# Attention layer: mask add and row maximum of the scores fused into one vector instruction per head, and the vector engine's main loop unrolled

A Trainium2 kernel in raw Bass, reviewed for correctness before it was run.

## The reference

~~~python
import numpy as np
import jax
import jax.numpy as jnp
def _softmax(x, axis=-1):
    return jax.nn.softmax(x, axis=axis)
def _gelu(x):
    return jax.nn.gelu(x, approximate=True)
def _silu(x):
    return jax.nn.silu(x)
def _sigmoid(x):
    return jax.nn.sigmoid(x)
def _layernorm(x, axis=-1, eps=1e-05):
    m = jnp.mean(x, axis=axis, keepdims=True)
    v = jnp.var(x, axis=axis, keepdims=True)
    return (x - m) / jnp.sqrt(v + eps)
def _scatter_add(tgt, idx, src, axis=0):
    return tgt.at[idx].add(src)
def _segment_sum(src, seg, n):
    return jax.ops.segment_sum(src, seg, n)
kernel_name = 'mk_adj_preln_d4_adj_r2_c3cbf2'
def setup_inputs(seed: int=0):
    np.random.seed(seed)
    _w = jnp.asarray
    def _rec_inputs():
        import jax
        import jax.numpy as jnp
        _gk = jax.random.key(seed)
        x = 7.22e-05 + 1 * jax.random.normal(jax.random.fold_in(_gk, 1), (64, 128, 256), jnp.float32)
        _w = (1.0 + jnp.arange(128, dtype=jnp.float32)) ** (-0.5)
        _w = _w / _w.mean()
        _pij = jnp.clip(0.125 * _w[:, None] * _w[None, :], 0.0, 1.0)
        _a = jax.random.uniform(jax.random.fold_in(_gk, 2), (128, 128)) < _pij
        _af = _a.astype(jnp.float32)
        adj = _af
        return (x, adj)
    x, adj = _rec_inputs()
    def _L0_gnn_setup():
        import jax, jax.numpy as jnp
        import numpy as np
        B, N, D = (8, 1024, 256)
        key = jax.random.key(seed)
        k1, k2, k3, k4, k5 = jax.random.split(key, 5)
        neuron_states = jax.random.normal(k1, (B, N, D), dtype=jnp.float32)
        adjacency = jax.random.randint(k2, (N, N), 0, 2).astype(jnp.float32)
        scale = 1.0 / np.sqrt(D)
        Wq = jax.random.normal(k3, (D, D), dtype=jnp.float32) * scale
        Wk = jax.random.normal(k4, (D, D), dtype=jnp.float32) * scale
        Wv = jax.random.normal(k5, (D, D), dtype=jnp.float32) * scale
        return {'neuron_states': neuron_states, 'adjacency': adjacency, 'Wq': Wq, 'Wk': Wk, 'Wv': Wv}
    _L0_gnn_all = _L0_gnn_setup()
    _L0_gnn_in = {k: v for k, v in _L0_gnn_all.items() if k in ('Wq', 'Wk', 'Wv')}
    del _L0_gnn_all
    def _L1_gnn_setup():
        import jax, jax.numpy as jnp
        import numpy as np
        ALPHA = 0.2
        key = jax.random.key(seed)
        k0, k1, k2, k3 = jax.random.split(key, 4)
        B, N, C, F = (64, 512, 256, 256)
        x = jax.random.normal(k0, (B, N, C), dtype=jnp.float32)
        W = jax.random.normal(k1, (C, F), dtype=jnp.float32) * (1.414 / np.sqrt(C + F))
        a = jax.random.normal(k2, (2 * F, 1), dtype=jnp.float32) * (1.414 / np.sqrt(2 * F + 1))
        beta = jnp.ones((1,), dtype=jnp.float32)
        mask = (jax.random.uniform(k3, (N, N)) < 0.3).astype(jnp.float32)
        return {'x': x, 'W': W, 'a': a, 'beta': beta, 'mask': mask}
    _L1_gnn_all = _L1_gnn_setup()
    _L1_gnn_in = {k: v for k, v in _L1_gnn_all.items() if k in ('W', 'a', 'beta')}
    del _L1_gnn_all
    def _L2_gnn_setup():
        import jax, jax.numpy as jnp
        import numpy as np
        B, N, F_IN, F_OUT = (16, 1024, 256, 256)
        key = jax.random.key(seed)
        k1, k2, k3 = jax.random.split(key, 3)
        x = jax.random.normal(k1, (B, N, F_IN), dtype=jnp.float32)
        adj = jax.random.uniform(k2, (N, N), dtype=jnp.float32)
        bound = np.sqrt(6.0 / F_OUT)
        weight = jax.random.uniform(k3, (F_IN, F_OUT), dtype=jnp.float32, minval=-bound, maxval=bound)
        bias = jnp.zeros((F_OUT,), dtype=jnp.float32)
        return {'x': x, 'adj': adj, 'weight': weight, 'bias': bias}
    _L2_gnn_all = _L2_gnn_setup()
    _L2_gnn_in = {k: v for k, v in _L2_gnn_all.items() if k in ('weight', 'bias')}
    del _L2_gnn_all
    def _L3_gnn_setup():
        import jax, jax.numpy as jnp
        import numpy as np
        B, N, D, H = (4, 1024, 256, 8)
        HD = D // H
        key = jax.random.key(seed)
        ks = jax.random.split(key, 10)
        x = jax.random.normal(ks[0], (B, N, D), dtype=jnp.float32)
        adj = (jax.random.uniform(ks[1], (N, N)) < 0.1).astype(jnp.float32)
        s = 1.0 / np.sqrt(D)
        Wq = jax.random.normal(ks[2], (D, D), dtype=jnp.float32) * s
        Wk = jax.random.normal(ks[3], (D, D), dtype=jnp.float32) * s
        Wv = jax.random.normal(ks[4], (D, D), dtype=jnp.float32) * s
        Wo = jax.random.normal(ks[5], (D, D), dtype=jnp.float32) * s
        bq = jnp.zeros((D,), jnp.float32)
        bk = jnp.zeros((D,), jnp.float32)
        bv = jnp.zeros((D,), jnp.float32)
        bo = jnp.zeros((D,), jnp.float32)
        return {'x': x, 'adj': adj, 'Wq': Wq, 'bq': bq, 'Wk': Wk, 'bk': bk, 'Wv': Wv, 'bv': bv, 'Wo': Wo, 'bo': bo}
    _L3_gnn_all = _L3_gnn_setup()
    _L3_gnn_in = {k: v for k, v in _L3_gnn_all.items() if k in ('Wq', 'bq', 'Wk', 'bk', 'Wv', 'bv', 'Wo', 'bo')}
    del _L3_gnn_all
    return {'x': x, 'adj': adj, 'L0_gnn_Wq': _L0_gnn_in['Wq'], 'L0_gnn_Wk': _L0_gnn_in['Wk'], 'L0_gnn_Wv': _L0_gnn_in['Wv'], 'L1_gnn_W': _L1_gnn_in['W'], 'L1_gnn_a': _L1_gnn_in['a'], 'L1_gnn_beta': _L1_gnn_in['beta'], 'L2_gnn_weight': _L2_gnn_in['weight'], 'L2_gnn_bias': _L2_gnn_in['bias'], 'L3_gnn_Wq': _L3_gnn_in['Wq'], 'L3_gnn_bq': _L3_gnn_in['bq'], 'L3_gnn_Wk': _L3_gnn_in['Wk'], 'L3_gnn_bk': _L3_gnn_in['bk'], 'L3_gnn_Wv': _L3_gnn_in['Wv'], 'L3_gnn_bv': _L3_gnn_in['bv'], 'L3_gnn_Wo': _L3_gnn_in['Wo'], 'L3_gnn_bo': _L3_gnn_in['bo']}
def reference(x, adj, L0_gnn_Wq, L0_gnn_Wk, L0_gnn_Wv, L1_gnn_W, L1_gnn_a, L1_gnn_beta, L2_gnn_weight, L2_gnn_bias, L3_gnn_Wq, L3_gnn_bq, L3_gnn_Wk, L3_gnn_bk, L3_gnn_Wv, L3_gnn_bv, L3_gnn_Wo, L3_gnn_bo):
    import jax
    import jax.numpy as jnp
    def _L0_gnn_ref(neuron_states, adjacency, Wq, Wk, Wv):
        import jax, jax.numpy as jnp
        import numpy as np
        B, N, D = (8, 1024, 256)
        q = jnp.einsum('bnd,ed->bne', neuron_states, Wq)
        k = jnp.einsum('bnd,ed->bne', neuron_states, Wk)
        v = jnp.einsum('bnd,ed->bne', neuron_states, Wv)
        rel = jnp.einsum('bnd,bmd->bnm', q, k)
        rel = adjacency.T[None, :, :] * rel
        rel = rel / jnp.linalg.norm(rel, axis=2, keepdims=True)
        return jnp.einsum('bnm,bmd->bnd', rel, v)
    def _L1_gnn_ref(x, W, a, beta, mask):
        import jax, jax.numpy as jnp
        import numpy as np
        ALPHA = 0.2
        F_ = W.shape[1]
        h = jnp.einsum('bnc,cf->bnf', x, W)
        a1, a2 = (a[:F_, 0], a[F_:, 0])
        s1 = jnp.einsum('bnf,f->bn', h, a1)
        s2 = jnp.einsum('bnf,f->bn', h, a2)
        e = jax.nn.leaky_relu(s1[:, :, None] + s2[:, None, :], negative_slope=ALPHA)
        e = e * mask[None, :, :]
        att = jax.nn.softmax(e, axis=2)
        h_prime = jnp.einsum('bij,bjf->bif', att, h)
        return jax.nn.elu(h_prime + beta * h)
    def _L2_gnn_ref(x, adj, weight, bias):
        import jax, jax.numpy as jnp
        import numpy as np
        B, N, F_IN, F_OUT = (16, 1024, 256, 256)
        deg = adj.sum(axis=1)
        deg_inv_sqrt = jnp.where(deg > 0, jax.lax.rsqrt(deg), 0.0)
        norm_adj = adj * deg_inv_sqrt[:, None] * deg_inv_sqrt[None, :]
        support = jnp.einsum('bni,io->bno', x, weight)
        output = jnp.einsum('nm,bmo->bno', norm_adj, support)
        return output + bias
    def _L3_gnn_ref(x, adj, Wq, bq, Wk, bk, Wv, bv, Wo, bo):
        import jax, jax.numpy as jnp
        import numpy as np
        B, N, D, H = (4, 1024, 256, 8)
        HD = D // H
        b, n, d = x.shape
        q = (x @ Wq + bq).reshape(b, n, H, HD)
        k = (x @ Wk + bk).reshape(b, n, H, HD)
        v = (x @ Wv + bv).reshape(b, n, H, HD)
        scores = jnp.einsum('bqhd,bkhd->bhqk', q, k) / jnp.sqrt(jnp.float32(HD))
        scores = scores + (1.0 - adj)[None, None, :, :] * -1000000000.0
        attn = jax.nn.softmax(scores, axis=-1)
        out = jnp.einsum('bhqk,bkhd->bqhd', attn, v).reshape(b, n, d)
        return out @ Wo + bo
    h = jnp.maximum(_layernorm(x, axis=-1), 0.0)
    x = x + _L0_gnn_ref(h, adj, L0_gnn_Wq, L0_gnn_Wk, L0_gnn_Wv)
    h = jnp.maximum(_layernorm(x, axis=-1), 0.0)
    x = x + _L1_gnn_ref(h, L1_gnn_W, L1_gnn_a, L1_gnn_beta, adj)
    h = jnp.maximum(_layernorm(x, axis=-1), 0.0)
    x = x + _L2_gnn_ref(h, adj, L2_gnn_weight, L2_gnn_bias)
    h = jnp.maximum(_layernorm(x, axis=-1), 0.0)
    x = x + _L3_gnn_ref(h, adj, L3_gnn_Wq, L3_gnn_bq, L3_gnn_Wk, L3_gnn_bk, L3_gnn_Wv, L3_gnn_bv, L3_gnn_Wo, L3_gnn_bo)
    return x
_drawn_inputs = setup_inputs
def setup_inputs(seed=0):
    import zlib
    import numpy as np
    out = dict(_drawn_inputs(seed))
    spreads = {'L2_gnn_bias': (0.0, 0.1),
     'L3_gnn_bq': (0.0, 0.8),
     'L3_gnn_bk': (0.0, 0.8),
     'L3_gnn_bv': (0.0, 0.1),
     'L3_gnn_bo': (0.0, 0.1)}
    factors = {'L1_gnn_a': 6.414}
    for name, (base, spread) in spreads.items():
        noise = np.random.default_rng([zlib.crc32(name.encode()), seed]).standard_normal(out[name].shape)
        drawn = base * np.exp(spread * noise) if base else spread * noise
        out[name] = jnp.asarray(drawn.astype(out[name].dtype))
    for name, factor in factors.items():
        out[name] = (out[name] * factor).astype(out[name].dtype)
    return out
~~~

## The kernel before

This version passed the check below.

Parts that the change does not touch are left out, as marked.

~~~python
from contextlib import ExitStack
import numpy as np
import concourse.bass as bass
from concourse import mybir
F32 = mybir.dt.float32
F32R = mybir.dt.float32r
ALU = mybir.AluOpType
ACT = mybir.ActivationFunctionType
AX_X = mybir.AxisListType.X
def gnn_stack_kernel(nc, x, adj, w):
    GRAPHS, N, D = x.shape
    PAIRS = GRAPHS // 2
    C = D // 128
    HEADS = 8
    HD = D // HEADS
    R = 128 // HD
    EPS = 1e-5
    ALPHA = 0.2
    QSCALE = float(HD) ** -0.5
    out = w["out"]
    assert N == 128 and C == 2 and HD == 32 and GRAPHS % 2 == 0
    with ExitStack() as ctx:
        def sb(name, shape, dt=F32):
            return ctx.enter_context(nc.sbuf_tensor(name, shape, dt))
        def sem(name):
            return ctx.enter_context(nc.semaphore(name))
        bank = [ctx.enter_context(nc.psum_tensor(f"bank{i}", [128, 512], F32)) for i in range(8)]
# ... lines 28 to 38 left out
        rows = sb("rows", [128, 3, D])
        mbias = sb("mbias", [128, N])
        wq3 = [sb(f"wq3_{k}", [128, C, D], F32R) for k in range(2)]
        wk3 = [sb(f"wk3_{k}", [128, C, D], F32R) for k in range(2)]
# ... lines 43 to 67 left out
        rnorm = sb("rnorm", [128, 2])
        wide = [sb(f"wide{g}", [128, HEADS, N]) for g in range(2)]
        prob = [sb(f"prob{g}", [128, HEADS, N]) for g in range(2)]
        probT = sb("probT", [128, HEADS, N])
# ... lines 72 to 74 left out
        adj_pair = adj_sb[:, :].unsqueeze(1).to_broadcast([128, 2, N])
        mbias_pair = mbias[:, :].unsqueeze(1).to_broadcast([128, 2, N])
        def x_of(p, g):
            return xs[:, bass.ds(2 * p + g, 1), :].rearrange("p a d -> p (a d)")
        def x_pair(p):
            return xs[:, bass.ds(2 * p, 2), :]
        def since(n):
            return max(n, 0) if isinstance(n, int) else n
        def moments(dve, p, dve_step, b=0):
            for g in range(2):
# ... lines 85 to 92 left out
        def root_argument(dve, p, dve_step, stats_ready, b=0):
            dve.wait_ge(dve_step, 2 * p + 2)
            nc.vector.tensor_scalar(nmean[:, b, :], mv[:, b, :, 0], -1.0, None, ALU.mult)
            nc.vector.tensor_scalar(vare[:, b, :], mv[:, b, :, 1], EPS, None, ALU.add).then_inc(stats_ready, 1)
        def layer_norm_stats(dve, p, dve_step, stats_ready, b=0):
            moments(dve, p, dve_step, b)
# ... lines 99 to 133 left out
        FIRST = 4
        HT, MM, WV, W1, WA, AT = bank[0], bank[7], bank[3], bank[4], bank[5], bank[6]
        raw = [sb(f"raw{k}", [128, C, D]) for k in range(5)]
        with ExitStack() as cctx:
            def tmp(name, shape):
                return cctx.enter_context(nc.sbuf_tensor(name, shape, F32))
# ... lines 140 to 145 left out
            def as_chunks(ps):
                return ps[:, :].rearrange("p (c n) -> p c n", c=C)
            with nc.Block() as block:
                @block.sync
                def _(sp):
# ... lines 151 to 154 left out
                    sp.dma_start(w1[:, :, 0:D], chunks(w["L1_gnn_W"])).then_inc(v1_loaded, 16)
                    with nc.allow_non_contiguous_dma("columns of small vectors"):
                        sp.dma_start(a12[:, :, :].rearrange("p k c -> p (k c)"),
                                     w["L1_gnn_a"].rearrange("(k p) o -> p (k o)", p=128)).then_inc(v1_loaded, 16)
# ... lines 159 to 201 left out
                def _(dve):
# ... lines 203 to 209 left out
                    dve.wait_ge(adj_loaded, 16)
                    nc.vector.tensor_reduce(deg[:, 0:1], adj_sb[:, :], AX_X, ALU.add).then_inc(deg_step, 1)
                    dve.wait_ge(deg_step, 1)
                    nc.vector.tensor_scalar(deg[:, 1:2], deg[:, 0:1], 0.0, None, ALU.is_gt)
                    nc.vector.tensor_scalar(deg[:, 2:3], deg[:, 0:1], float(np.finfo(np.float32).tiny), None,
                                            ALU.max).then_inc(deg_step, 1)
                    dve.wait_ge(c_high, 1)
                    nc.vector.tensor_tensor(m_qk[1][:, :, :], as_chunks(MM), m_qk[0][:, :, :].bitcast(F32), ALU.subtract)
                    dve.wait_ge(high_ready, 1)
                    nc.vector.scalar_tensor_tensor(hT_low, HT[:, :], 0.0, hT_high.bitcast(F32), ALU.max,
                                                   ALU.subtract).then_inc(low_ready, 1)
                    dve.wait_ge(x_second, 16)
                    layer_norm_stats(dve, 1, dstep, stats_ready)
                    dve.wait_ge(deg_root, 1)
                    nc.vector.tensor_tensor(deg[:, 3:4], deg[:, 1:2], deg[:, 4:5], ALU.mult).then_inc(deg_step, 1)
                    nc.vector.tensor_scalar(mbias[:, :], adj_sb[:, :], -1.0, 1e9, ALU.add, ALU.mult)
                    dve.wait_ge(deg_step, 3)
                    nc.vector.tensor_scalar(adjn[:, :], adj_sb[:, :], deg[:, 3:4], None, ALU.mult).then_inc(adjn_ready, 1)
                    dve.wait_ge(turned, 2)
                    nc.vector.tensor_copy(w1T[:, :, :], as_chunks(W1)).then_inc(w1T_ready, 1)
# ... lines 230 to 237 left out
                    dve.wait_ge(adjT_done, 1)
                    nc.vector.tensor_scalar(nadjT[:, :], AT[:, 0:N], deg[:, 3:4], None, ALU.mult)
                    dve.wait_ge(rows_loaded, 96)
                    nc.vector.tensor_scalar(bq[:, :], bq[:, :], QSCALE, None, ALU.mult)
                    dve.wait_ge(c_ones, 1)
                    dve.wait_ge(wa_done, 1)
                    nc.vector.tensor_copy(w1[:, :, D:D + 1], WA[:, 0:2 * C:2].unsqueeze(2))
                    for c in range(C):
                        ins = nc.vector.tensor_scalar(wa2[:, c, :], ones[:, :], WA[:, 2 * c + 1:2 * c + 2], None, ALU.mult)
                    ins.then_inc(c_low, 1)
                    dve.wait_ge(c_low, 1)
                @block.scalar
                def _(act):
# ... lines 251 to 254 left out
                    act.dma_start(beta[:, :], w["L1_gnn_beta"].rearrange("(o n) -> o n", o=1).to_broadcast([128, 1])).then_inc(rows_loaded, 16)
                    with nc.allow_non_contiguous_dma("columns of small vectors"):
                        act.dma_start(bq[:, :], w["L3_gnn_bq"].rearrange("(c p) -> p c", p=128)).then_inc(rows_loaded, 16)
                        act.dma_start(bk[:, :], w["L3_gnn_bk"].rearrange("(c p) -> p c", p=128)).then_inc(rows_loaded, 16)
# ... lines 259 to 275 left out
        def relu_norm(act, p, b, dst, shift_ready):
            act.wait_ge(shift_ready, p + 1)
            for g in range(2):
                ins = nc.scalar.activation(dst[:, g, :], x_of(p, g), ACT.Relu, bias=shift[:, b, g:g + 1],
                                           scale=rstd[:, b, g:g + 1])
            return ins
        def gather_nodes(pe, ps, p, src, xn_ready):
            pe.wait_ge(xn_ready, p + 1)
            for c in range(C):
                for g in range(2):
                    ins = nc.tensor.matmul(ps[:, (2 * c + g) * N:(2 * c + g + 1) * N],
                                           src[:, g, c * 128:(c + 1) * 128], nadjT[:, :], start=True, stop=True)
            return ins
        def node_product(ps_g, weight, g):
# ... lines 290 to 292 left out
        PARTS = ((0, 0), (0, 1), (1, 0))
# ... lines 294 to 306 left out
        HT, TT, VV, RR, NO, OO = bank[0:6]
        with nc.Block() as block:
            @block.sync
            def _(sp):
                sp.dma_start(xs[:, 2 * FIRST:2 * FIRST + 2, :],
                             x[2 * FIRST:2 * FIRST + 2, :, :].rearrange("g n d -> n g d")).then_inc(x_loaded, 16)
                with sp.Fori(FIRST + 1, PAIRS) as p:
                    sp.wait_ge(x_loaded, 16 * (p - FIRST))
                    sp.dma_start(x_pair(p), x[bass.ds(2 * p, 2), :, :].rearrange("g n d -> n g d")).then_inc(x_loaded, 16)
            @block.tensor
            def _(pe):
# ... lines 318 to 338 left out
                def outputs(p):
                    pe.wait_ge(relsq_ready, p + 1)
                    pe.wait_ge(x_done, since(p))
                    for g in range(2):
                        nc.tensor.matmul(NO[:, g:g + 1], relsq[:, g, :], ones[:, 0:1], start=True, stop=True)
                    pe.wait_ge(v_ready, p + 1)
                    pe.wait_ge(relm_low, p + 1)
# ... lines 346 to 361 left out
                step(2)
                with pe.Fori(1, PAIRS // 2 - 1) as j:
                    step(2 * j + 1)
                    step(2 * j + 2)
# ... lines 366 to 373 left out
            def _(act):
# ... lines 375 to 401 left out
                def step(p):
# ... lines 403 to 406 left out
                    relation_high(p)
                with act.Fori(0, PAIRS // 2 - 1) as j:
                    step(2 * j + 1)
                    step(2 * j + 2)
# ... lines 411 to 420 left out
            def _(pool):
# ... lines 422 to 435 left out
                def step(p):
# ... lines 437 to 439 left out
                    inverse_root(pool, p + 3, stats_ready, rstd_ready)
                with pool.Fori(0, PAIRS // 2 - 2) as j:
                    step(2 * j + 1)
                    step(2 * j + 2)
# ... lines 444 to 450 left out
            def _(dve):
# ... lines 452 to 462 left out
                def low_part(p):
                    dve.wait_ge(high_ready, p + 1)
                    nc.vector.scalar_tensor_tensor(hT_low, HT[:, :], 0.0, hT_high.bitcast(F32), ALU.max,
                                                   ALU.subtract).then_inc(low_ready, 1)
                def mask(p):
# ... lines 468 to 479 left out
                def update(p):
                    dve.wait_ge(rn_ready, p + 1)
                    for g in range(2):
                        ins = nc.vector.scalar_tensor_tensor(x_of(p, g), OO[:, g * D:(g + 1) * D], rnorm[:, g:g + 1],
                                                             x_of(p, g), ALU.mult, ALU.add)
                    ins.then_inc(x_done, 1)
                for k, parts in enumerate((w2, wq3, wk3, wv3, wo3)):
# ... lines 487 to 493 left out
                def step(p):
# ... lines 495 to 500 left out
                    update(p - 1)
                with dve.Fori(0, PAIRS // 2 - 2) as j:
                    step(2 * j + 1)
                    step(2 * j + 2)
# ... lines 505 to 520 left out
            h_done, val_ready, e_done = sem("l1_h_done"), sem("l1_val_ready"), sem("l1_e_done")
            e_ready, em_ready, nmax_ready = sem("l1_e_ready"), sem("l1_em_ready"), sem("l1_nmax_ready")
            prob_ready, pt_done, pt_ready, att_done = sem("l1_prob_ready"), sem("l1_pt_done"), sem("l1_pt_ready"), sem("l1_att_done")
            l1_pt_ready = pt_ready
# ... lines 525 to 529 left out
            HT, HG, PT, EE, UU = bank[0], (bank[1], bank[2]), bank[3], bank[4], bank[5]
            valb = [val, val1]
            bh = [wide[b][:, 0:4, :].rearrange("p a n -> p (a n)").rearrange("p (g d) -> p g d", g=2) for b in range(2)]
            u_sb = wide[0][:, 4:8, :].rearrange("p a n -> p (a n)")
            umin = wide[1][:, 4:8, :].rearrange("p a n -> p (a n)")
            eu = prob[0][:, 0:4, :].rearrange("p a n -> p (a n)")
            elu = prob[0][:, 4:8, :].rearrange("p a n -> p (a n)")
            e_sb, em, p1, p1T = (prob[1][:, 2 * k:2 * k + 2, :] for k in range(4))
            el = tT[:, 1, :, :]
            nmax, rsum, rinv = small[:, 0:2], small[:, 2:4], small[:, 4:6]
            @block.tensor
            def _(pe):
# ... lines 542 to 562 left out
                def attend(p, b):
                    pe.wait_ge(pt_ready, p + 1)
                    pe.wait_ge(u_ready, since(p))
                    for g in range(2):
                        ins = nc.tensor.matmul(UU[:, g * D:(g + 1) * D], p1T[:, g, :], valb[b][:, g, 0:D], start=True, stop=True)
                    ins.then_inc(att_done, 1)
                def step(p, b, first=False, last=False, before=None):
                    product(p)
                    if not first:
                        turn_prob(p - 1)
                    if before is not None:
                        pe.wait_ge(before, PAIRS)
                    spread(p)
# ... lines 576 to 579 left out
                    if not first:
                        attend(p - 1, 1 - b)
                step(0, 0, first=True, before=l0_x_done)
                step(1, 1)
                with pe.Fori(0, PAIRS // 4 - 1) as j:
                    for i in range(4):
                        step(4 * j + 2 + i, i % 2)
                step(PAIRS - 2, 0)
                step(PAIRS - 1, 1, last=True)
                turn_prob(PAIRS - 1)
                pe.wait_ge(val_ready, PAIRS)
# ... lines 591 to 593 left out
            def _(act):
# ... lines 595 to 616 left out
                def softmax_exp(p):
                    act.wait_ge(nmax_ready, p + 1)
                    act.wait_ge(pt_done, since(p))
                    act.wait_ge(rinv_ready, since(p))
                    for g in range(2):
                        ins = nc.scalar.activation(p1[:, g, :], em[:, g, :], ACT.Exp, bias=nmax[:, g:g + 1],
                                                   accum_out=rsum[:, g:g + 1])
                    ins.then_inc(prob_ready, 1)
                def elu_exp(p):
                    act.wait_ge(umin_ready, p + 1)
                    act.wait_ge(elu_ready, since(p))
                    nc.scalar.activation(eu, umin, ACT.Exp).then_inc(eu_ready, 1)
                def step(p, b, lag=2, last=False, norms=True):
                    copy_h(p, b)
                    if lag >= 2:
# ... lines 632 to 646 left out
                step(3, 1)
                with act.Fori(1, PAIRS // 4 - 1) as j:
                    for i in range(4):
                        step(4 * j + i, i % 2)
                step(PAIRS - 4, 0)
                step(PAIRS - 3, 1)
                step(PAIRS - 2, 0, norms=False)
                step(PAIRS - 1, 1, last=True, norms=False)
                elu_exp(PAIRS - 2)
                act.wait_ge(l2_yt_done, 1)
# ... lines 657 to 662 left out
            def _(pool):
                def beta_h(p, b):
                    pool.wait_ge(val_ready, p + 1)
                    pool.wait_ge(u_ready, since(p - 1))
                    nc.gpsimd.tensor_tensor(bh[b], valb[b][:, :, 0:D], beta[:, :].unsqueeze(2).to_broadcast([128, 2, D]), ALU.mult).then_inc(bh_ready, 1)
                def add(p):
                    pool.wait_ge(elu_ready, p + 1)
                    nc.gpsimd.tensor_tensor(x_pair(p), x_pair(p), elu.rearrange("p (g d) -> p g d", g=2),
                                            ALU.add).then_inc(x_done, 1)
                def step(p, b, lag=2, norms=True):
                    beta_h(p, b)
                    if norms:
# ... lines 675 to 677 left out
                    if lag >= 2:
                        add(p - 2)
                step(0, 0, lag=0)
                step(1, 1, lag=1)
                step(2, 0)
                step(3, 1)
                with pool.Fori(1, PAIRS // 4 - 1) as j:
                    for i in range(4):
                        step(4 * j + i, i % 2)
                for p in range(PAIRS - 4, PAIRS):
                    step(p, p % 2, norms=p + 3 < PAIRS)
                add(PAIRS - 2)
                add(PAIRS - 1)
            @block.vector
            def _(dve):
# ... lines 693 to 697 left out
                def elu_max(p):
                    dve.wait_ge(eu_ready, p + 1)
                    dve.wait_ge(x_done, since(p))
                    nc.vector.scalar_tensor_tensor(elu, eu, -1.0, u_sb, ALU.add, ALU.max).then_inc(elu_ready, 1)
                def leaky(p):
                    dve.wait_ge(e_ready, p + 1)
                    nc.vector.scalar_tensor_tensor(el, e_sb, ALPHA, e_sb, ALU.mult, ALU.max).then_inc(leaky_ready, 1)
                def mask(p):
                    dve.wait_ge(leaky_ready, p + 1)
                    dve.wait_ge(prob_ready, since(p))
                    nc.vector.tensor_tensor(em, el, adj_pair, ALU.mult).then_inc(em_ready, 1)
                def maximum(p):
                    dve.wait_ge(em_ready, p + 1)
                    nc.vector.tensor_reduce(nmax, em, AX_X, ALU.max, negate=True).then_inc(nmax_ready, 1)
                def gather(p, b):
                    dve.wait_ge(att_done, p + 1)
# ... lines 714 to 716 left out
                    for g in range(2):
                        ins = nc.vector.scalar_tensor_tensor(u_sb[:, g * D:(g + 1) * D], UU[:, g * D:(g + 1) * D],
                                                             rinv[:, g:g + 1], bh[b][:, g, :], ALU.mult, ALU.add)
                    ins.then_inc(u_ready, 1)
                    dve.wait_ge(u_ready, p + 1)
                    dve.wait_ge(eu_ready, since(p))
                    nc.vector.tensor_scalar(umin, u_sb, 0.0, None, ALU.min).then_inc(umin_ready, 1)
                def step(p, b, lag=2, norms=True, last=False):
                    if lag >= 2:
                        gather(p - 2, b)
# ... lines 727 to 748 left out
                step(3, 1)
                with dve.Fori(1, PAIRS // 4 - 1) as j:
                    for i in range(4):
                        step(4 * j + i, i % 2)
# ... lines 753 to 769 left out
            YT, OO, TQ = bank[0:2], bank[2:4], bank[7]
            xnb = [xn, xn2]
            @block.tensor
            def _(pe):
# ... lines 774 to 785 left out
                for p in range(1, 4):
                    if p > 1:
                        gather(p, p % 2)
                    outputs(p - 1, (p - 1) % 2)
                with pe.Fori(1, PAIRS // 4) as j:
                    for i in range(4):
                        gather(4 * j + i, i % 2)
# ... lines 793 to 797 left out
            def _(act):
# ... lines 799 to 805 left out
                normalise(3, 1)
                with act.Fori(0, PAIRS // 4 - 1) as j:
                    for i in range(4):
                        copy_high(4 * j + 2 + i, i % 2)
# ... lines 810 to 815 left out
            def _(pool):
                def add_bias(p):
                    pool.wait_ge(xn_ready, p + 1)
                    nc.gpsimd.tensor_tensor(x_pair(p), x_pair(p), rows[:, 0:1, :].to_broadcast([128, 2, D]),
                                            ALU.add).then_inc(bias_done, 1)
                add_bias(0)
                root_and_shift(pool, 3, stats_ready, rstd_ready, shift_ready, 1)
                add_bias(1)
                with pool.Fori(1, PAIRS // 4) as j:
                    for i in range(4):
                        root_and_shift(pool, 4 * j + i, stats_ready, rstd_ready, shift_ready, i % 2)
# ... lines 827 to 832 left out
            def _(dve):
# ... lines 834 to 836 left out
                def update(p, b):
                    dve.wait_ge(out_done, p + 1)
                    dve.wait_ge(bias_done, p + 1)
                    nc.vector.tensor_tensor(x_pair(p), OO[b][:, :].rearrange("p (g d) -> p g d", g=2), x_pair(p),
                                            ALU.add).then_inc(x_done, 1)
                def step(p, b, first=False, norms=True):
                    if norms:
                        dve.wait_ge(xn_ready, p + 2)
# ... lines 845 to 851 left out
                    if norms:
                        root_argument(dve, p + 3, dstep, stats_ready, 1 - b)
                step(0, 0, first=True)
                dve.wait_ge(l1_x_done, PAIRS)
                step(1, 1, first=True)
                step(2, 0)
                step(3, 1)
                with dve.Fori(1, PAIRS // 4 - 1) as j:
                    for i in range(4):
                        step(4 * j + i, i % 2)
# ... lines 862 to 873 left out
                dve.wait_ge(l3_high_ready, 1)
                nc.vector.scalar_tensor_tensor(hT_low, TQ[:, :], 0.0, hT_high.bitcast(F32), ALU.max,
                                               ALU.subtract).then_inc(l3_low_ready, 1)
                update(PAIRS - 2, 0)
# ... lines 878 to 880 left out
            q_done, q_ready, k_done, k_ready = sem("l3_q_done"), sem("l3_q_ready"), sem("l3_k_done"), sem("l3_k_ready")
            v_done, v_ready, s_done, s_masked = sem("l3_v_done"), sem("l3_v_ready"), sem("l3_s_done"), sem("l3_s_masked")
            high_ready, low_ready, o_high_ready = l3_high_ready, l3_low_ready, sem("l3_o_high_ready")
            nmax_ready, exp_done, rinv_ready = sem("l3_nmax_ready"), sem("l3_exp_done"), sem("l3_rinv_ready")
            prob_ready, pt_done, pt_ready = sem("l3_prob_ready"), sem("l3_pt_done"), sem("l3_pt_ready")
            o_done, o_ready, y_done, x_done = sem("l3_o_done"), sem("l3_o_ready"), sem("l3_y_done"), sem("l3_x_done")
            stats_ready, rstd_ready = l3_stats_ready, l3_rstd_ready
            bias_done, stored = sem("l3_bias_done"), sem("l3_stored")
            SS, PT, OT, TQ = bank[0:4], bank[4:6], bank[6], bank[7]
            VV, YY = PT
            KK = SS[3]
            nmax = [small[:, 8 * g:8 * g + 8] for g in range(2)]
            rsum = [small[:, 24 + 8 * g:32 + 8 * g] for g in range(2)]
            rinv = [small[:, 40 + 8 * g:48 + 8 * g] for g in range(2)]
            @block.tensor
            def _(pe):
# ... lines 897 to 903 left out
                def project_k(p):
                    pe.wait_ge(s_masked, 2 * R * p)
                    feature_product(KK, wk3).then_inc(k_done, 1)
                def project_v(t, g):
                    pe.wait_ge(pt_ready, since(2 * t - 3))
                    node_split_product(VV[:, 0:D], wv3, g).then_inc(v_done, 1)
                def scores(t, g):
                    for r in range(R):
                        pe.wait_ge(s_masked, since(R * t + r + 1 - R))
                        for c in range(C):
                            rows_r = slice(HD * r, HD * (r + 1))
                            ins = nc.tensor.matmul(SS[r][:, c * N:(c + 1) * N], qT[rows_r, c, g, :], kT[rows_r, c, g, :],
                                                   start=True, stop=True)
                        ins.then_inc(s_done, 1)
                def turn_prob(t, g, half, values=None, outputs=None):
                    pe.wait_ge(prob_ready, 2 * t + half + 1)
                    if half == 0:
                        pe.wait_ge(v_ready, values)
                    if outputs is not None:
                        pe.wait_ge(x_done, outputs)
                    for k in range(4):
                        ins = nc.tensor.transpose(PT[half][:, k * N:(k + 1) * N], prob[g][:, 4 * half + k, :], ident[:, :])
                    ins.then_inc(pt_done, 1)
                def attend(t, g):
                    pe.wait_ge(o_ready, since(t))
                    for half in range(2):
                        pe.wait_ge(pt_ready, 2 * t + half + 1)
                        for r in range(2 * half, 2 * half + 2):
                            for c in range(C):
                                h = c * R + r
                                ins = nc.tensor.matmul(OT[HD * r:HD * (r + 1), c * N:(c + 1) * N],
                                                       val[:, g, HD * h:HD * (h + 1)], probT[:, r * C + c, :], start=True, stop=True)
                    ins.then_inc(o_done, 1)
                def project_o(p):
# ... lines 938 to 971 left out
                project_k(0)
                pair(0, first=True)
                pair(1)
                with pe.Fori(2, PAIRS - 1) as p:
                    pair(p)
                pair(PAIRS - 1, last=True)
                turn_prob(2 * PAIRS - 1, 1, 0, values=2 * PAIRS)
                turn_prob(2 * PAIRS - 1, 1, 1)
# ... lines 980 to 982 left out
            def _(act):
# ... lines 984 to 987 left out
                def copy_q(p):
                    act.wait_ge(q_done, p + 1)
                    for c in range(C):
                        ins = nc.scalar.activation(qT[:, c, :, :].rearrange("p g n -> p (g n)"), TQ[:, c * 2 * N:(c + 1) * 2 * N],
                                                   ACT.Identity, bias=bq[:, c:c + 1], scale=QSCALE)
                    ins.then_inc(q_ready, 1)
                def exponentials(t, g, half, start=0, end=4):
                    act.wait_ge(nmax_ready, 2 * t + half + 1)
                    for k in range(4 * half + start, 4 * half + end):
                        ins = nc.scalar.activation(prob[g][:, k, :], wide[g][:, k, :], ACT.Exp, bias=nmax[g][:, k:k + 1],
                                                   accum_out=rsum[g][:, k:k + 1])
                    if end == 4:
                        ins.then_inc(exp_done, 1)
                def copy_pT(t, half):
                    act.wait_ge(pt_done, 2 * t + half + 1)
                    act.wait_ge(o_done, since(t))
                    nc.scalar.copy(probT[:, 4 * half:4 * half + 4, :].rearrange("p r n -> p (r n)"),
                                   PT[half][:, :]).then_inc(pt_ready, 1)
                def copy_o(t, g):
                    act.wait_ge(o_done, t + 1)
# ... lines 1008 to 1020 left out
                    copy_pT(2 * p, 0)
                    exponentials(2 * p + 1, 1, 0, start=2)
                    if not last:
                        copy_q(p + 1)
                    copy_pT(2 * p, 1)
                    exponentials(2 * p + 1, 1, 1)
                    copy_o(2 * p, 0)
                copy_q(0)
                pair(0, first=True)
                with act.Fori(1, PAIRS - 1) as p:
                    pair(p)
                pair(PAIRS - 1, last=True)
                copy_pT(2 * PAIRS - 1, 0)
                copy_pT(2 * PAIRS - 1, 1)
                copy_o(2 * PAIRS - 1, 1)
            @block.gpsimd
            def _(pool):
                def add_bias(p):
                    pool.wait_ge(xn_ready, p + 1)
                    nc.gpsimd.tensor_tensor(x_pair(p), x_pair(p), rows[:, 2:3, :].to_broadcast([128, 2, D]),
                                            ALU.add).then_inc(bias_done, 1)
                def divide(t, g, half):
                    pool.wait_ge(rinv_ready, 2 * t + half + 1)
                    heads = slice(4 * half, 4 * half + 4)
                    nc.gpsimd.tensor_tensor(prob[g][:, heads, :], prob[g][:, heads, :],
                                            rinv[g][:, heads].unsqueeze(2).to_broadcast([128, 4, N]),
                                            ALU.mult).then_inc(prob_ready, 1)
                def pair(p, norms=True, first=False):
                    if not first:
                        add_bias(p)
                    divide(2 * p, 0, 0)
                    divide(2 * p, 0, 1)
                    if first:
                        inverse_root(pool, 2, stats_ready, rstd_ready)
                    divide(2 * p + 1, 1, 0)
                    if norms:
                        inverse_root(pool, p + 3, stats_ready, rstd_ready)
                    divide(2 * p + 1, 1, 1)
                pair(0, first=True)
                add_bias(0)
                with pool.Fori(1, PAIRS - 3) as p:
                    pair(p)
                for p in range(PAIRS - 3, PAIRS):
                    pair(p, norms=False)
            @block.vector
            def _(dve):
                def normalise(p):
                    dve.wait_ge(rstd_ready, p + 1)
                    dve.wait_ge(tr_done, since(p))
                    for g in range(2):
                        ins = nc.vector.tensor_scalar(xn[:, g, :], x_of(p, g), mv[:, 0, g, 0:1], rstd[:, 0, g:g + 1],
                                                      ALU.subtract, ALU.mult)
                    ins.then_inc(xn_ready, 1)
                def copy_k(p):
                    dve.wait_ge(k_done, p + 1)
                    for c in range(C):
                        ins = nc.vector.tensor_scalar(kT[:, c, :, :].rearrange("p g n -> p (g n)"), KK[:, c * 2 * N:(c + 1) * 2 * N],
                                                      bk[:, c:c + 1], None, ALU.add)
                    ins.then_inc(k_ready, 1)
                def copy_v(t, g):
                    dve.wait_ge(v_done, t + 1)
                    nc.vector.tensor_tensor(val[:, g, 0:D], VV[:, 0:D], rows[:, 1, :], ALU.add).then_inc(v_ready, 1)
                def mask_max(t, g, half):
                    for r in range(2 * half, 2 * half + 2):
                        dve.wait_ge(s_done, R * t + r + 1)
                        nc.vector.tensor_tensor(wide[g][:, r * C:(r + 1) * C, :],
                                                SS[r][:, 0:C * N].rearrange("p (c n) -> p c n", c=C),
                                                mbias_pair, ALU.add).then_inc(s_masked, 1)
                    dve.wait_ge(s_masked, R * t + 2 * half + 2)
                    nc.vector.tensor_reduce(nmax[g][:, 4 * half:4 * half + 4], wide[g][:, 4 * half:4 * half + 4, :],
                                            AX_X, ALU.max, negate=True).then_inc(nmax_ready, 1)
                def inverse(t, g, half):
                    dve.wait_ge(exp_done, 2 * t + half + 1)
                    nc.vector.reciprocal(rinv[g][:, 4 * half:4 * half + 4],
                                         rsum[g][:, 4 * half:4 * half + 4]).then_inc(rinv_ready, 1)
                def low_h(p):
                    dve.wait_ge(high_ready, p + 1)
                    nc.vector.scalar_tensor_tensor(hT_low, TQ[:, :], 0.0, hT_high.bitcast(F32), ALU.max,
                                                   ALU.subtract).then_inc(low_ready, 1)
                def low_o(t, g):
                    dve.wait_ge(o_high_ready, t + 1)
                    nc.vector.tensor_tensor(oTs[1][:, g, :, :], OT[:, 0:D].rearrange("p (c n) -> p c n", c=C),
                                            oTs[0][:, g, :, :].bitcast(F32), ALU.subtract).then_inc(o_ready, 1)
                def update(p):
                    dve.wait_ge(y_done, p + 1)
                    dve.wait_ge(bias_done, p + 1)
                    nc.vector.tensor_tensor(x_pair(p), YY[:, :].rearrange("p (g d) -> p g d", g=2), x_pair(p),
                                            ALU.add).then_inc(x_done, 1)
                def pair(p, first=False, last=False, norms=True, normal=True):
                    mask_max(2 * p, 0, 0)
                    mask_max(2 * p, 0, 1)
                    if not first:
                        low_o(2 * p - 1, 1)
                    copy_v(2 * p + 1, 1)
                    inverse(2 * p, 0, 0)
                    mask_max(2 * p + 1, 1, 0)
                    if not last:
                        low_h(p + 1)
                    inverse(2 * p, 0, 1)
                    if first:
                        layer_norm_stats(dve, 2, dstep, stats_ready)
                    if not first:
                        update(p - 1)
                    mask_max(2 * p + 1, 1, 1)
                    inverse(2 * p + 1, 1, 0)
                    if normal:
                        normalise(p + 2)
                    if norms:
                        moments(dve, p + 3, dstep)
                    if not last:
                        copy_k(p + 1)
                    if norms:
                        mean_variance(dve, p + 3, dstep)
                        root_argument(dve, p + 3, dstep, stats_ready)
                    if not last:
                        copy_v(2 * p + 2, 0)
                    inverse(2 * p + 1, 1, 1)
                    low_o(2 * p, 0)
                copy_v(0, 0)
                normalise(1)
                copy_k(0)
                pair(0, first=True)
                with dve.Fori(1, PAIRS - 3) as p:
                    pair(p)
                pair(PAIRS - 3, norms=False)
                pair(PAIRS - 2, norms=False, normal=False)
                pair(PAIRS - 1, last=True, norms=False, normal=False)
                low_o(2 * PAIRS - 1, 1)
                update(PAIRS - 1)
            @block.sync
            def _(sp):
                with sp.Fori(0, PAIRS) as p:
                    sp.wait_ge(x_done, 1)
                    sp.wait_ge(x_done, p + 1)
                    sp.dma_start(out[bass.ds(2 * p, 2), :, :].rearrange("g n d -> n g d"), x_pair(p)).then_inc(stored, 16)
                sp.wait_ge(stored, 16 * PAIRS)
_INS = ["x", "adj", "L0_gnn_Wq", "L0_gnn_Wk", "L0_gnn_Wv", "L1_gnn_W", "L1_gnn_a", "L1_gnn_beta", "L2_gnn_weight",
        "L2_gnn_bias", "L3_gnn_Wq", "L3_gnn_bq", "L3_gnn_Wk", "L3_gnn_bk", "L3_gnn_Wv", "L3_gnn_bv", "L3_gnn_Wo", "L3_gnn_bo"]
def kernel(**inputs):
    import numpy as _np
    import concourse.bacc as _bacc
    from concourse import mybir as _mybir
    from concourse.bass_utils import run_bass_kernel_spmd as _run
    nc = _bacc.Bacc("TRN2", target_bir_lowering=False, num_devices=1)
    arrays, aps = {}, {}
    for name in _INS:
        a = _np.ascontiguousarray(inputs[name])
        arrays[f"in_{name}_dram"] = a
        aps[name] = nc.dram_tensor(f"in_{name}_dram", a.shape, _mybir.dt.from_np(a.dtype), kind="ExternalInput").ap()
    aps["out"] = nc.dram_tensor("out_0_dram", inputs["x"].shape, _mybir.dt.from_np(_np.dtype("float32")),
                                kind="ExternalOutput").ap()
    gnn_stack_kernel(nc, aps["x"], aps["adj"], aps)
    r = _run(nc, [arrays], core_ids=[0])
    return r.results[0]["out_0_dram"]
~~~

## The change

The last layer's `mask_max` added the adjacency mask to two heads of scores at a time, then ran a separate reduction for the negated row maximum. The new version makes one `tensor_tensor_reduce` per head that reads the scores from PSUM, adds `mbias`, writes `wide` and leaves the negated maximum in `nmax` through its accumulator output. The aim is to drop the 1x `tensor_reduce` pass and the vector engine's wait on its own `s_masked`. The vector engine's loop over pairs becomes a Python loop, so that its trips are unrolled.

~~~diff
--- before.py
+++ after.py
@@ -1082,14 +1082,15 @@
                     nc.vector.tensor_tensor(val[:, g, 0:D], VV[:, 0:D], rows[:, 1, :], ALU.add).then_inc(v_ready, 1)
                 def mask_max(t, g, half):
                     for r in range(2 * half, 2 * half + 2):
                         dve.wait_ge(s_done, R * t + r + 1)
-                        nc.vector.tensor_tensor(wide[g][:, r * C:(r + 1) * C, :],
-                                                SS[r][:, 0:C * N].rearrange("p (c n) -> p c n", c=C),
-                                                mbias_pair, ALU.add).then_inc(s_masked, 1)
-                    dve.wait_ge(s_masked, R * t + 2 * half + 2)
-                    nc.vector.tensor_reduce(nmax[g][:, 4 * half:4 * half + 4], wide[g][:, 4 * half:4 * half + 4, :],
-                                            AX_X, ALU.max, negate=True).then_inc(nmax_ready, 1)
+                        for c in range(C):
+                            k = r * C + c
+                            ins = nc.vector.tensor_tensor_reduce(out=wide[g][:, k, :], in0=SS[r][:, c * N:(c + 1) * N],
+                                                                 in1=mbias[:, :], scale=-1.0, scalar=3e38, op0=ALU.add, op1=ALU.min,
+                                                                 accum_out=nmax[g][:, k:k + 1])
+                        ins.then_inc(s_masked, 1)
+                    ins2 = None
                 def inverse(t, g, half):
                     dve.wait_ge(exp_done, 2 * t + half + 1)
                     nc.vector.reciprocal(rinv[g][:, 4 * half:4 * half + 4],
                                          rsum[g][:, 4 * half:4 * half + 4]).then_inc(rinv_ready, 1)
@@ -1139,9 +1140,9 @@
                 copy_v(0, 0)
                 normalise(1)
                 copy_k(0)
                 pair(0, first=True)
-                with dve.Fori(1, PAIRS - 3) as p:
+                for p in range(1, PAIRS - 3):
                     pair(p)
                 pair(PAIRS - 3, norms=False)
                 pair(PAIRS - 2, norms=False, normal=False)
                 pair(PAIRS - 1, last=True, norms=False, normal=False)
~~~

## The check

The check is the build for the chip, then a run in the instruction-level simulator with its race detector on. The run must end, and the outputs must be finite and agree with the reference within bounds. The ways it can end:

A. it passes
B. a data race: two accesses to the same memory (SBUF, PSUM or DRAM) that nothing orders, a PSUM bank conflict among them
C. a semaphore race: a wait that different increments can meet, or an increment or clear that is not ordered with a wait and can change what the wait sees
D. deadlock or hang: instructions wait on each other for ever, whether the build finds the cycle, the simulator stops, or the run times out
E. NaN or inf turns up in an output or on the way
F. wrong values: finite, but they differ from the reference by more than the check allows
G. a read of memory that was never written or still holds another tile's data, or an access out of bounds
H. the build refuses the kernel: no space, an operand or instruction that the hardware rules do not allow, or a check of the builder such as low-precision accumulation
I. the chip stops the program with an error

## The review, before the run

**Semaphore counts (highest risk).** The change touches two semaphores of the last block, and PAIRS is 32, so t runs 0..63.

- `s_masked`: the old code incremented it once per r. The new code does `ins.then_inc(s_masked, 1)` after the c loop, also once per r. That is 4 per t and 256 in all. `scores` waits for `R * t + r + 1 - R` and `project_k` for `2 * R * p`, so both still match. The increment sits on the second head's instruction, behind the first on an in-order queue. The same `for ...: ins = ...; ins.then_inc` form is used throughout the version that passed.
- `nmax_ready`: the removed `tensor_reduce` carried `.then_inc(nmax_ready, 1)`, and the new body has nothing in its place. It ends in `ins2 = None`. In this block the name is bound to `sem("l3_nmax_ready")`, a fresh semaphore. The second layer's `l1_nmax_ready` is another one, so its increments do not help.
- The consumer is unchanged: `act.wait_ge(nmax_ready, 2 * t + half + 1)` in `exponentials`. It needs 1 for t=0, half=0 and 128 by the end. The count stays at 0.

**Consequence, engine by engine.** ScalarE stops at its first `exponentials` call in `pair(0, first=True)`. No `exp_done` is issued. VectorE runs `mask_max(0, 0, 0)`, `mask_max(0, 0, 1)` and `copy_v(1, 1)`, then stops in `inverse(0, 0, 0)` at `dve.wait_ge(exp_done, 1)`. GpSimd's `divide(0, 0, 0)` waits on `rinv_ready`, TensorE's `turn_prob` on `prob_ready`, and SP's first store on `x_done`. None can move. This is the unsatisfiable semaphore wait that the Trainium skill's "Debugging Trainium Hangs" lists first among the causes of a kernel hang.

**Buffers.**
- `wide[g]`: VectorE writes and ScalarE reads. The write for the next t follows `inverse` waits on `exp_done`, as before. Safe.
- `nmax[g]`: column k = r*C + c covers 0..7, with the same layout that `exponentials` reads. Its only read order was `nmax_ready`, which is now missing, but the reader blocks instead of racing.
- `SS[r]`: PE overwrites it only after `s_masked`, which follows both reads. Safe.
- The dropped self-wait on `s_masked` protected the `tensor_reduce` that read `wide`. That reader is gone, so nothing needs the wait.

**Shapes and operands.** `wide[g][:, k, :]`, `SS[r][:, c*N:(c+1)*N]` and `mbias[:, :]` are all [128, 128] fp32. Only one tensor input is in PSUM, which the Trainium skill's "PSUM — Partial Sum Buffer" allows for VectorE. The immediate 3e38 fits in fp32. Whether the builder takes `tensor_tensor_reduce` with add and min is not shown by any other call in the visible code, so a refusal is the main rival outcome.

**Unrolled loop.** `range(1, PAIRS - 3)` covers the same trips as the `Fori`. `since(p)` accepts ints, and the other engines keep their own loops. Safe.

**Numerics, behind the hang.** `scale=-1.0` with `op1=ALU.min` gives min(-(s+m)), the wanted negated maximum, if the scale acts before the reduction. If the scaled value is also what lands in `wide`, then `wide` holds -(s+m). `exponentials` still computes exp(wide + nmax) with no negative scale, and a masked entry would give exp(about 1e9), which is inf. The run cannot get far enough to show it.

**Least trusted place:** the end of `mask_max`, where `nmax_ready` lost its only increment.

Chances: A 1, B 2, C 1, D 67, E 2, F 2, G 1, H 23, I 1.

Forecast: D.

## The result

The version deadlocked.

~~~text
DeadlockException: Deadlock detected!
simulate(): machine quiescent with 32 timeline(s) still parked — deadlock:
  core 0 I-3058: parked on SemWait { wait: SyncWait { sync_type: semaphore, id: 204, ant_name: Some("l3_prob_ready"), wait_mode: sem_ge_imm, wait_value: Some(1), wait_reg: None }, receive_overhead_ns: 12 }
  core 0 I-3568: parked on DeviceAcquire { device: Engine { engine: Activation, component: WAIT_STAGE }, role: OTHER, parts: DeviceParts { mask: 65535, mode: 0 } }
  core 0 I-3568: parked on SemWait { wait: SyncWait { sync_type: semaphore, id: 201, ant_name: Some("l3_nmax_ready"), wait_mode: sem_ge_imm, wait_value: Some(1), wait_reg: None }, receive_overhead_ns: 8 }
  core 0 I-3570: parked on DeviceAcquire { device: Engine { engine: Activation, component: WAIT_STAGE }, role: OTHER, parts: DeviceParts { mask: 65535, mode: 0 } }
  core 0 I-3571: parked on DeviceAcquire { device: Engine { engine: Activation, component: WAIT_STAGE }, role: OTHER, parts: DeviceParts { mask: 65535, mode: 0 } }
  core 0 I-3572: parked on DeviceAcquire { device: Engine { engine: Activation, component: WAIT_STAGE }, role: OTHER, parts: DeviceParts { mask: 65535, mode: 0 } }
  core 0 I-3574: parked on DeviceAcquire { device: Engine { engine: Activation, component: WAIT_STAGE }, role: OTHER, parts: DeviceParts { mask: 65535, mode: 0 } }
  core 0 I-3733: parked on SemWait { wait: SyncWait { sync_type: semaphore, id: 203, ant_name: Some("l3_rinv_ready"), wait_mode: sem_ge_imm, wait_value: Some(1), wait_reg: None }, receive_overhead_ns: 35 }
  core 0 I-3735: parked on DeviceAcquire { device: Engine { engine: Pool, component: WAIT_STAGE }, role: OTHER, parts: DeviceParts { mask: 65535, mode: 0 } }
  core 0 I-3737: parked on DeviceAcquire { device: Engine { engine: Pool, component: WAIT_STAGE }, role: OTHER, parts: DeviceParts { mask: 65535, mode: 0 } }
  core 0 I-3739: parked on DeviceAcquire { device: Engine { engine: Pool, component: WAIT_STAGE }, role: OTHER, parts: DeviceParts { mask: 65535, mode: 0 } }
  core 0 I-3741: parked on DeviceAcquire { device: Engine { engine: Pool, component: WAIT_STAGE }, role: OTHER, parts: DeviceParts { mask: 65535, mode: 0 } }
  core 0 I-3743: parked on DeviceAcquire { device: Engine { engine: Pool, component: WAIT_STAGE }, role: OTHER, parts: DeviceParts { mask: 65535, mode: 0 } }
  core 0 I-3745: parked on DeviceAcquire { device: Engine { engine: Pool, component: WAIT_STAGE }, role: OTHER, parts: DeviceParts { mask: 65535, mode: 0 } }
[cut]
~~~

## The repair

A later version passed the same check. Against the failing version:

~~~diff
--- before.py
+++ after.py
@@ -986,21 +986,21 @@
                     act.wait_ge(v_done, since(2 * p))
                     nc.scalar.activation(hT_high, TQ[:, :], ACT.Relu).then_inc(high_ready, 1)
                 def copy_q(p):
                     act.wait_ge(q_done, p + 1)
                     for c in range(C):
                         ins = nc.scalar.activation(qT[:, c, :, :].rearrange("p g n -> p (g n)"), TQ[:, c * 2 * N:(c + 1) * 2 * N],
                                                    ACT.Identity, bias=bq[:, c:c + 1], scale=QSCALE)
                     ins.then_inc(q_ready, 1)
                 def exponentials(t, g, half, start=0, end=4):
-                    act.wait_ge(nmax_ready, 2 * t + half + 1)
+                    act.wait_ge(s_masked, R * t + 2 * half + 2)
                     for k in range(4 * half + start, 4 * half + end):
-                        ins = nc.scalar.activation(prob[g][:, k, :], wide[g][:, k, :], ACT.Exp, bias=nmax[g][:, k:k + 1],
+                        ins = nc.scalar.activation(prob[g][:, k, :], wide[g][:, k, :], ACT.Exp, bias=nmax[g][:, k:k + 1], scale=-1.0,
                                                    accum_out=rsum[g][:, k:k + 1])
                     if end == 4:
                         ins.then_inc(exp_done, 1)
                 def copy_pT(t, half):
                     act.wait_ge(pt_done, 2 * t + half + 1)
                     act.wait_ge(o_done, since(t))
                     nc.scalar.copy(probT[:, 4 * half:4 * half + 4, :].rearrange("p r n -> p (r n)"),
                                    PT[half][:, :]).then_inc(pt_ready, 1)
                 def copy_o(t, g):
~~~

## Why

**The cause.** The old `mask_max` ended in a `tensor_reduce` that carried `.then_inc(nmax_ready, 1)`. The change deleted that instruction, and its increment went with it. The new body increments only `s_masked`, through `ins.then_inc(s_masked, 1)`, and closes with `ins2 = None`. The consumer was left as it was: `act.wait_ge(nmax_ready, 2 * t + half + 1)` in `exponentials`.

No printed line increments `l3_nmax_ready` any more. The message shows the semaphore short of 1, so no line left out raised it either. In the printed code this is a wait with no producer at all.

**How the message comes about.**
- ScalarE runs `copy_q(0)` and then enters `pair(0, first=True)`. The message has I-3568 on Activation waiting for `l3_nmax_ready` with `wait_value: Some(1)`. 2t + half + 1 equals 1 only at t = 0, half = 0, so this is the first softmax exponential.
- VectorE runs `copy_v(0, 0)`, `normalise(1)` and `copy_k(0)`. In `pair(0, first=True)` it passes both `mask_max(0, 0, ...)` calls and `copy_v(1, 1)`, then reaches `inverse(0, 0, 0)`, which waits for `exp_done` to reach 1. That increment comes after the exponentials ScalarE is stuck on. VectorE's entry is not in the visible part of the message; this step is read from the code.
- GpSimd's first action in the last layer is `divide(0, 0, 0)`, which waits for `rinv_ready` ≥ 1 from that `inverse`. The message shows `l3_rinv_ready` at wait value 1.
- TensorE's `turn_prob(0, 0, 0)` waits for `prob_ready` ≥ 1 from that `divide`. The message shows `l3_prob_ready` at wait value 1.

The chain has one root. The visible `WAIT_STAGE` entries are all on Activation and Pool and name no other semaphore.

**The repair.** One line removes the deadlock: `act.wait_ge(s_masked, R * t + 2 * half + 2)`. `s_masked` rises once per r, so by 4 per t. After r = 0 and 1 of trip t it stands at 4t + 2, and after r = 2 and 3 at 4t + 4. These are the waits for half 0 and half 1. The last wait, at t = 63 and half 1, is 256, which equals all the increments.

This is a cure. The increments come from the instruction stream that writes both `wide` and `nmax`, so the wait orders the data that `exponentials` reads, and the repaired version passed with the race detector on.

The added `scale=-1.0` has nothing to do with the hang. It mends a second fault that the hang hid. The repaired version agrees with the reference while computing exp(nmax − wide). So `wide` must hold −(score + mask), and the minimum in `nmax` is the negated row maximum.

Without that scale, a masked entry, where `mbias` is −1e9, would enter the exponential at about +1e9 or more and overflow (not run). Raising `nmax_ready` again when the last instruction of `mask_max` completes would have ended this deadlock and left the sign wrong (not run).

The repair's diff leaves the fused instruction and the unrolled `for p in range(1, PAIRS - 3)` alone, so neither had to change.

**Not settled.** The message is cut, so the waits of VectorE and SP are not confirmed by the tool. No run shows the values that the missing scale alone would give.

## On a chip

The fault would do harm on a chip as well: no printed instruction raises `l3_nmax_ready`, so ScalarE would wait for ever and the execute would end in the runtime's timeout. This rests on the code and on the Trainium skill's "Debugging Trainium Hangs", which counts unsatisfiable semaphore waits among the causes of a kernel hang.

## The review in hindsight

The review was right in letter and cause. The deciding step was to follow each semaphore that the edited lines touch: "the removed `tensor_reduce` carried `.then_inc(nmax_ready, 1)`, and the new body has nothing in its place". It then checked that the block binds the name to a fresh semaphore and that the consumer was unchanged. The waits it predicted for ScalarE, GpSimd and TensorE appear in the message with value 1.

It also saw the sign of `wide` as a doubt behind the hang, and the `scale=-1.0` of the repair confirms that doubt.

There is one small gap. It states that VectorE gets through `copy_v(1, 1)` without closing the step, although TensorE's order inside `pair` is left out. The version before supplies the argument. There too `copy_v(1, 1)` stood ahead of `inverse(0, 0, 0)`, and `turn_prob(0, 0, 0)` depended on that `inverse`. Since that version ran to the end, TensorE must issue that value product before `turn_prob(0, 0, 0)`.

The 23 given to a refused build was open on the printed code; the run shows that the build accepted the fused instruction.

## What to carry to other kernels

When an instruction is deleted or fused away, list the semaphore increments attached to it and find every wait on those semaphores, on all engines. Each wait that is still needed must be met by other increments, or move to a semaphore whose increments show that the replacing instruction has completed, with the threshold counted again.
A fused instruction can also change what the intermediate buffer holds, here its sign, so its readers must be checked too. A deadlock can hide such a value fault until the wait is mended.
